# A change to a kernel

A Trainium2 kernel in raw Bass for eight cores. Each change is traced through the code before it is run; then its result is given, and at the end why.

## The inputs

From the reference program:

~~~python
kernel_name = 'mk_seq_preln_d1_jaxref_4096_1f4364'
def setup_inputs(seed: int = 0):
    np.random.seed(seed)
    _w = jnp.asarray
    def _L0_attn_setup():
        import jax, jax.numpy as jnp
        import numpy as np
        BLOCK_H = 32
        BLOCK_W = 32
        N_FEAT = 4096
        K_FEAT = 4096
        key = jax.random.key(seed)
        k1, k2, k3 = jax.random.split(key, 3)
        data = jax.random.normal(k1, (4, 1024, K_FEAT), dtype=jnp.float32)
        weight = jax.random.normal(k2, (N_FEAT, K_FEAT), dtype=jnp.float32) * 0.02
        nb, kb = (N_FEAT // BLOCK_H, K_FEAT // BLOCK_W)
        block_pattern = jax.random.randint(k3, (nb, kb), 0, 2, dtype=jnp.int32)
        mask = jnp.repeat(jnp.repeat(block_pattern, BLOCK_H, axis=0), BLOCK_W, axis=1)
        return {'data': data, 'weight': weight, 'mask': mask}
    _L0_attn_in = _L0_attn_setup()
    def _L0_ffn_setup():
        import jax, jax.numpy as jnp
        import numpy as np
        R = 16
        NUM_EXPERTS = 8
        TOP_K = 2
        LORA_ALPHA = 32
        SCALING = LORA_ALPHA / R
        key = jax.random.key(seed)
        ks = jax.random.split(key, 6)
        d_in, d_out = (4096, 4096)
        x = jax.random.normal(ks[0], (4, 2048, d_in), dtype=jnp.float32)
        W_base = jax.random.normal(ks[1], (d_out, d_in), dtype=jnp.float32) * 0.02
        b_base = jax.random.normal(ks[2], (d_out,), dtype=jnp.float32) * 0.02
        W_router = jax.random.normal(ks[3], (NUM_EXPERTS, d_in), dtype=jnp.float32) * 0.01
        A = jax.random.normal(ks[4], (NUM_EXPERTS, R, d_in), dtype=jnp.float32) * 0.02
        B = jax.random.normal(ks[5], (NUM_EXPERTS, d_out, R), dtype=jnp.float32) * 0.02
        return {'x': x, 'W_base': W_base, 'b_base': b_base, 'W_router': W_router, 'A': A, 'B': B}
    _L0_ffn_in = _L0_ffn_setup()
    _d = {
        "L0_attn_data": _L0_attn_in["data"],
        "L0_attn_weight": _L0_attn_in["weight"],
        "L0_attn_mask": _L0_attn_in["mask"],
        "L0_ffn_W_base": _L0_ffn_in["W_base"],
        "L0_ffn_b_base": _L0_ffn_in["b_base"],
        "L0_ffn_W_router": _L0_ffn_in["W_router"],
        "L0_ffn_A": _L0_ffn_in["A"],
        "L0_ffn_B": _L0_ffn_in["B"],
    }
    _x0 = _d["L0_attn_data"]
    _d["L0_attn_data"] = jax.random.normal(jax.random.fold_in(jax.random.key(seed), 1), (2, 4096, 4096), dtype=_x0.dtype)
    del _x0
    return _d
~~~

## The kernel

This version passes the check below.

~~~python
import numpy as np
import ml_dtypes
import concourse.bass as bass
import concourse.mybir as mybir
from concourse.bass_utils import run_bass_kernel_spmd
F32 = mybir.dt.float32
BF16 = mybir.dt.bfloat16
I32 = mybir.dt.int32
AF = mybir.ActivationFunctionType
ALU = mybir.AluOpType
AX = mybir.AxisListType
D = 4096
NT = 32
T = 1024
TC = T + 2
PC = 342
N_CORES = 8
NWB = 4
NXC = 16
NST = 4
def build_core_program():
    nc = bass.Bass("TRN2", target_bir_lowering=False, dynamic_dma_scratch_size=16384)
    xt_in = nc.dram_tensor("xt_in", [NT, 128, T], F32, kind="ExternalInput").ap()
    w1_in = nc.dram_tensor("w1_in", [NT, 128, D], F32, kind="ExternalInput").ap()
    mk_in = nc.dram_tensor("mk_in", [NT, 128, D], I32, kind="ExternalInput").ap()
    w2_in = nc.dram_tensor("w2_in", [NT, 128, D], F32, kind="ExternalInput").ap()
    a_in = nc.dram_tensor("a_in", [128, D], F32, kind="ExternalInput").ap()
    b_in = nc.dram_tensor("b_in", [128, D], F32, kind="ExternalInput").ap()
    cst_in = nc.dram_tensor("cst_in", [128, 580], F32, kind="ExternalInput").ap()
    yt_out = nc.dram_tensor("yt_out", [NT, 128, T], F32, kind="ExternalOutput").ap()
    from contextlib import ExitStack
    with ExitStack() as ctx:
        e = ctx.enter_context
        X = e(nc.sbuf_tensor([128, NT, TC], BF16))
        X1 = e(nc.sbuf_tensor([128, NT, TC], BF16))
        W = e(nc.sbuf_tensor([128, NWB, D], BF16))
        MK = e(nc.sbuf_tensor([128, 2, D], BF16))
        ms = e(nc.sbuf_tensor([128, 2, 128], BF16))
        mb = e(nc.sbuf_tensor([128, 2, 128], BF16))
        rbc = e(nc.sbuf_tensor([128, TC], F32))
        nbc = e(nc.sbuf_tensor([128, TC], F32))
        tt_ = e(nc.sbuf_tensor([128, TC], F32))
        uu_ = e(nc.sbuf_tensor([128, TC], F32))
        sq = e(nc.sbuf_tensor([128, 2, T], BF16))
        cst = e(nc.sbuf_tensor([128, 580], F32))
        wrs = e(nc.sbuf_tensor([128, NT, 32], BF16))
        onesb = e(nc.sbuf_tensor([128, 128], BF16))
        onesf = e(nc.sbuf_tensor([128, 128], F32))
        idb = e(nc.sbuf_tensor([128, 128], BF16))
        bdb = e(nc.sbuf_tensor([128, 128], BF16))
        pickb = e(nc.sbuf_tensor([128, 16], BF16))
        q32 = e(nc.sbuf_tensor([128, 16], F32))
        qr = e(nc.sbuf_tensor([128, 16], F32))
        q3 = e(nc.sbuf_tensor([128, 48], BF16))
        r3b = e(nc.sbuf_tensor([128, 128], BF16))
        eps = e(nc.sbuf_tensor([128, 1], F32))
        wsum = e(nc.sbuf_tensor([128, 8], F32))
        crb = e(nc.sbuf_tensor([128, 8], F32))
        ltok = e(nc.sbuf_tensor([128, 80], F32))
        tok = e(nc.sbuf_tensor([128, 64], F32))
        rt = e(nc.sbuf_tensor([128, 10, 64], F32))
        psl = [e(nc.psum_tensor(f"pslot{i}", [128, 1536], F32)) for i in range(2)]
        pS = e(nc.psum_tensor("pstat", [128, 512], F32))
        pM = e(nc.psum_tensor("pmisc", [128, 512], F32))
        x1flat = X1[:].rearrange("p a c -> p (a c)")
        xflat = X[:].rearrange("p a c -> p (a c)")
        ln2f = xflat[:, 0:8192].bitcast(F32)
        ln1f = x1flat[:, 16 * TC:16 * TC + 1024].bitcast(F32)
        ssb = [ln1f[:, 0:512], ln2f[:, 0:512]]
        bdf, idf = cst[:, 0:128], cst[:, 128:256]
        sel, pick = cst[:, 256:276], cst[:, 276:292]
        bias, wr32 = cst[:, 292:324], cst[:, 324:580]
        bp = xflat[:, 8192:8192 + D]
        hw = xflat[:, 12288:12288 + TC]
        cexp = xflat[:, 13824:13824 + T]
        yst = [xflat[:, 16384 + 2048 * i:16384 + 2048 * (i + 1)].bitcast(F32) for i in range(NST)]
        mean_t = tok[:, 0:8]
        rstd_t = q32[:, 0:8]
        nmr_t = q32[:, 8:16]
        var_t = tok[:, 24:32]
        sd_t = tok[:, 32:40]
        m2_t = tok[:, 40:48]
        mx_t = tok[:, 48:56]
        sc_t = tok[:, 56:64]
        sCst = e(nc.semaphore("consts_landed"))
        sX = [e(nc.semaphore(f"x_chunk{c}_landed")) for c in range(NXC)]
        sM = [e(nc.semaphore(f"mask_slot{i}_landed")) for i in range(2)]
        sW = [e(nc.semaphore(f"weight_slot{i}_landed")) for i in range(NWB)]
        sMh = [e(nc.semaphore(f"mask_tile1_half{h}_landed")) for h in range(2)]
        sWq = [[e(nc.semaphore(f"weight_tile{n}_quarter{q}_landed")) for q in range(4)] for n in (1, 2)]
        sBp = e(nc.semaphore("lora_b_landed"))
        sIni = e(nc.semaphore("vector_constants_ready"))
        sDv = e(nc.semaphore("vector_own_chain"))
        sRed = e(nc.semaphore("mask_tile_summed"))
        sBd = e(nc.semaphore("mask_blocks_summed"))
        sMk = e(nc.semaphore("weight_tile_masked"))
        sMq = e(nc.semaphore("weight_quarter_masked"))
        sSq = e(nc.semaphore("x_squares_ready"))
        sS1 = e(nc.semaphore("x_stats_matmuls_done"))
        sSc = e(nc.semaphore("stats_copied"))
        sLt = e(nc.semaphore("stats_turned"))
        sVr = e(nc.semaphore("variance_ready"))
        sSd = e(nc.semaphore("deviation_ready"))
        sSp = e(nc.semaphore("factors_split"))
        sFl = e(nc.semaphore("factors_flipped"))
        sRt = e(nc.semaphore("factor_rows_ready"))
        sBc = e(nc.semaphore("broadcast_matmuls_done"))
        sCa = e(nc.semaphore("broadcast_copied"))
        sP = e(nc.semaphore("first_product_tile_done"))
        sEv = e(nc.semaphore("first_product_psum_free"))
        sX1 = e(nc.semaphore("x1_tile_ready"))
        sQ1 = e(nc.semaphore("x1_squares_ready"))
        sS2 = e(nc.semaphore("x1_stats_matmuls_done"))
        sA = e(nc.semaphore("lora_a_done"))
        sAe = e(nc.semaphore("lora_a_psum_free"))
        sDf = e(nc.semaphore("router_difference_ready"))
        sEx = e(nc.semaphore("router_exp_ready"))
        sCx = e(nc.semaphore("combine_spread"))
        sCm = e(nc.semaphore("combine_turned"))
        sHw = e(nc.semaphore("lora_hw_ready"))
        sF = e(nc.semaphore("second_product_tile_done"))
        sFe = e(nc.semaphore("second_product_psum_free"))
        sY = e(nc.semaphore("out_tile_ready"))
        sSt = [e(nc.semaphore(f"out_slot{i}_stored")) for i in range(NST)]
        def piece(slot, c):
            return psl[slot][:, 512 * c:512 * c + PC]
        def pieces3(slot):
            return psl[slot][:].rearrange("p (b c) -> p b c", c=512)[:, :, 0:PC]
        def as3(ap):
            return ap.rearrange("p (b c) -> p b c", c=PC)
        def colsum(slot):
            return psl[slot][:, 1024 + 340:1024 + 341]
        def w_landed(i):
            return 16 * (i // NWB + (0 if i % NWB in (1, 2) else 1))
        def mask_landed(n):
            return 16 * (n // 2 + (0 if n % 2 == 1 else 1))
        def prog_sync(y):
            y.dma_start(cst[:], cst_in).then_inc(sCst, 16)
            for n in range(NT - 1):
                y.wait_ge(sY, n + 1)
                y.dma_start(yt_out[n], yst[n % NST][:, 0:T]).then_inc(sSt[n % NST], 16)
            last = NT - 1
            for i, (lo, hi) in enumerate(((684, 1024), (0, 342), (342, 684))):
                y.wait_ge(sY, last + 1 + i)
                y.dma_start(yt_out[last][:, lo:hi], yst[last % NST][:, lo:hi]).then_inc(sSt[last % NST], 16)
            for i in range(NST):
                y.wait_ge(sSt[i], 16 * (NT // NST + (2 if i == last % NST else 0)))
        def prog_pool(g):
            def load_mask(n):
                if n >= 2:
                    g.wait_ge(sRed, n - 1)
                g.dma_start(MK[:, n % 2, :], mk_in[n], max_dma_last_dim=8192).then_inc(sM[n % 2], 16)
            def load_w1(n):
                if n >= NWB:
                    g.wait_ge(sP, n - NWB + 1)
                g.dma_start(W[:, n % NWB, :], w1_in[n], max_dma_last_dim=8192).then_inc(sW[n % NWB], 16)
            def load_x(c):
                g.dma_start(X[:, 2 * c:2 * c + 2, 0:T], xt_in[2 * c:2 * c + 2].rearrange("a p t -> p a t"),
                            max_dma_last_dim=8192).then_inc(sX[c], 16)
            load_mask(0)
            load_w1(0)
            for c in range(NXC):
                load_x(c)
            for n in (1, 2):
                if n == 1:
                    for h in range(2):
                        half = slice(2048 * h, 2048 * (h + 1))
                        g.dma_start(MK[:, 1, half], mk_in[1, :, half], max_dma_last_dim=8192).then_inc(sMh[h], 16)
                else:
                    load_mask(n)
                for q in range(4):
                    g.dma_start(W[:, n, 1024 * q:1024 * (q + 1)], w1_in[n, :, 1024 * q:1024 * (q + 1)],
                                max_dma_last_dim=8192).then_inc(sWq[n - 1][q], 16)
            for n in range(3, NT):
                load_mask(n)
                load_w1(n)
            g.wait_ge(sP, NT - NWB + 1)
            g.dma_start(W[:, NT % NWB, :], a_in, max_dma_last_dim=8192).then_inc(sW[NT % NWB], 16)
            for n in range(NT):
                i = NT + 1 + n
                if i - NWB < NT:
                    g.wait_ge(sP, i - NWB + 1)
                elif i - NWB == NT:
                    g.wait_ge(sA, 1)
                else:
                    g.wait_ge(sF, i - NWB - NT)
                g.dma_start(W[:, i % NWB, :], w2_in[n], max_dma_last_dim=8192).then_inc(sW[i % NWB], 16)
                if n == 2:
                    g.wait_ge(sP, NT)
                    g.dma_start(bp, b_in, max_dma_last_dim=8192).then_inc(sBp, 16)
        def prog_scalar(a):
            for kt in range(NT):
                a.wait_ge(sX[kt // 2], 16)
                if kt >= 2:
                    a.wait_ge(sS1, kt - 1)
                a.activation(sq[:, kt % 2, :], X[:, kt, 0:T], AF.Square).then_inc(sSq, 1)
            def sums_out(r):
                a.activation(ssb[r], pS[:], AF.Copy).then_inc(sSc, 1)
            def deviation(r):
                a.wait_ge(sVr, r + 1)
                a.activation(sd_t, var_t, AF.Sqrt, bias=eps[:]).then_inc(sSd, 1)
            def copy_factors(r):
                for i, (bc, bank) in enumerate(((rbc, pS), (rbc, pM), (nbc, pS), (nbc, pM))):
                    a.wait_ge(sBc, 4 * r + i + 1)
                    a.activation(bc[:, 512 * (i % 2):512 * (i % 2 + 1)], bank[:], AF.Copy).then_inc(sCa, 1)
            a.wait_ge(sS1, NT)
            sums_out(0)
            deviation(0)
            copy_factors(0)
            for n in range(NT):
                a.wait_ge(sX1, n + 1)
                if n < 2:
                    a.wait_ge(sS1, NT)
                else:
                    a.wait_ge(sS2, 2 * (n // 2))
                a.activation(sq[:, n % 2, :], X1[:, n, 0:T], AF.Square).then_inc(sQ1, 1)
            a.wait_ge(sS2, NT)
            sums_out(1)
            deviation(1)
            a.wait_ge(sDf, 1)
            a.activation(rt[:, 5, :], rt[:, 4, :], AF.Exp).then_inc(sEx, 1)
            copy_factors(1)
        def prog_vector(v):
            dv = 0
            def own(ins):
                nonlocal dv
                ins.then_inc(sDv, 1)
                dv += 1
                v.wait_ge(sDv, dv)
            def reduce_mask(n):
                m = MK[:, n % 2, :]
                v.wait_ge(sM[n % 2], mask_landed(n))
                own(v.tensor_tensor(m[:, 0:2048], m[:, 0:2048], m[:, 2048:4096], op=ALU.add))
                own(v.tensor_tensor(m[:, 0:1024], m[:, 0:1024], m[:, 1024:2048], op=ALU.add))
                own(v.tensor_tensor(m[:, 0:512], m[:, 0:512], m[:, 512:1024], op=ALU.add))
                own(v.tensor_tensor(m[:, 0:256], m[:, 0:256], m[:, 256:512], op=ALU.add))
                if n >= 2:
                    v.wait_ge(sBd, n - 1)
                v.tensor_tensor(ms[:, n % 2, :], m[:, 0:128], m[:, 128:256], op=ALU.add).then_inc(sRed, 1)
            def reduce_half(h):
                m = MK[:, 1, 2048 * h:2048 * (h + 1)]
                v.wait_ge(sMh[h], 16)
                own(v.tensor_tensor(m[:, 0:1024], m[:, 0:1024], m[:, 1024:2048], op=ALU.add))
                own(v.tensor_tensor(m[:, 0:512], m[:, 0:512], m[:, 512:1024], op=ALU.add))
                own(v.tensor_tensor(m[:, 0:256], m[:, 0:256], m[:, 256:512], op=ALU.add))
                own(v.tensor_tensor(m[:, 0:128], m[:, 0:128], m[:, 128:256], op=ALU.add))
            def compare_quarters(n):
                v.wait_ge(sBd, n + 1)
                if n == 2:
                    v.wait_ge(sMk, 1)
                own(v.tensor_single_scalar(mb[:, n % 2, :], (psl[1][:, 1024:1152] if n == 1 else pM[:, 0:128]),
                                           0.0, op=ALU.is_gt))
            def mask_quarters(n, quarters):
                mbn = mb[:, n % 2, :].rearrange("p (k j) -> p k j", j=4)
                for q in quarters:
                    v.wait_ge(sWq[n - 1][q], 16)
                    w4 = W[:, n, 1024 * q:1024 * (q + 1)].rearrange("p (k r j) -> p k r j", k=8, j=4)
                    v.tensor_tensor(w4, w4, mbn[:, 8 * q:8 * (q + 1)].unsqueeze(2).broadcast_to([128, 8, 32, 4]),
                                    op=ALU.mult).then_inc(sMq, 1)
            def mask_weights(n):
                v.wait_ge(sBd, n + 1)
                if n in (3, 4):
                    v.wait_ge(sMq, 4 * (n - 2))
                elif n >= 5:
                    v.wait_ge(sMk, n - 3)
                own(v.tensor_single_scalar(mb[:, n % 2, :], pM[:, 0:128], 0.0, op=ALU.is_gt))
                v.wait_ge(sW[n % NWB], w_landed(n))
                w4 = W[:, n % NWB, :].rearrange("p (k r j) -> p k r j", k=NT, j=4)
                v.tensor_tensor(w4, w4,
                                mb[:, n % 2, :].rearrange("p (k j) -> p k j", j=4).unsqueeze(2)
                                .broadcast_to([128, NT, 32, 4]),
                                op=ALU.mult).then_inc(sMk, 1)
            def variance(r):
                v.wait_ge(sLt, r + 1)
                if r == 1:
                    own(v.tensor_copy(crb[:], pM[:, 128:136]))
                own(v.tensor_copy(ltok[:], pM[:, 0:80]))
                lt3 = ltok[:].rearrange("p (t c) -> p t c", c=10)
                own(v.tensor_copy(mean_t, lt3[:, :, 8]))
                own(v.tensor_tensor(m2_t, mean_t, mean_t, op=ALU.mult))
                v.tensor_tensor(var_t, lt3[:, :, 9], m2_t, op=ALU.subtract).then_inc(sVr, 1)
            def factors(r):
                v.wait_ge(sSd, r + 1)
                own(v.reciprocal(rstd_t, sd_t))
                own(v.scalar_tensor_tensor(nmr_t, mean_t, -1.0, rstd_t, op0=ALU.mult, op1=ALU.mult))
                own(v.tensor_copy(q3[:, 0:16], q32[:]))
                own(v.tensor_tensor(qr[:], q32[:], q3[:, 0:16], op=ALU.subtract))
                own(v.tensor_copy(q3[:, 16:32], qr[:]))
                own(v.tensor_tensor(qr[:], qr[:], q3[:, 16:32], op=ALU.subtract))
                v.tensor_copy(q3[:, 32:48], qr[:]).then_inc(sSp, 1)
            def factor_rows(r):
                v.wait_ge(sFl, r + 1)
                v.tensor_copy(r3b[0:48, :], pM[0:48, 256:384]).then_inc(sRt, 1)
            def evict1_psum(n):
                slot = n % 2
                v.wait_ge(sP, n + 1)
                if n >= 1:
                    v.wait_ge(sX1, n)
                own(v.scalar_tensor_tensor(uu_[:, 0:T], nbc[:, 0:T], colsum(slot), X[:, n, 0:T],
                                           op0=ALU.mult, op1=ALU.add))
                v.tensor_tensor(as3(tt_[:]), pieces3(slot), as3(rbc[:]), op=ALU.mult).then_inc(sEv, 1)
            def evict1_sum(n):
                v.wait_ge(sEv, n + 1)
                v.tensor_tensor(X1[:, n, 0:T], tt_[:, 0:T], uu_[:, 0:T], op=ALU.add).then_inc(sX1, 1)
            v.memset(onesf[:], 1.0)
            v.memset(onesb[:], 1.0)
            v.memset(wrs[:], 1.0)
            v.memset(eps[:], 1e-5)
            v.memset(rbc[:], 0.0)
            v.memset(X[:, :, T:TC], 1.0)
            own(v.memset(X1[:, :, T:TC], 1.0))
            v.wait_ge(sCst, 16)
            v.tensor_copy(bdb[:], bdf).then_inc(sIni, 1)
            v.tensor_copy(idb[:], idf)
            v.tensor_copy(pickb[:], pick)
            own(v.tensor_copy(wrs[:, :, 0:8], wr32.rearrange("p (k c) -> p k c", c=8)))
            v.tensor_reduce(wsum[:], wrs[:, :, 0:8].rearrange("p k c -> p c k"), axis=AX.X,
                            op=ALU.add).then_inc(sIni, 1)
            reduce_mask(0)
            mask_weights(0)
            reduce_half(0)
            variance(0)
            reduce_half(1)
            v.tensor_tensor(ms[:, 1, :], MK[:, 1, 0:128], MK[:, 1, 2048:2176], op=ALU.add).then_inc(sRed, 1)
            compare_quarters(1)
            mask_quarters(1, (0,))
            factors(0)
            mask_quarters(1, (1, 2, 3))
            factor_rows(0)
            v.wait_ge(sCa, 4)
            evict1_psum(0)
            reduce_mask(2)
            compare_quarters(2)
            mask_quarters(2, (0, 1, 2, 3))
            evict1_sum(0)
            evict1_psum(1)
            evict1_sum(1)
            reduce_mask(3)
            for n in range(2, NT + 1):
                if n >= 3:
                    evict1_psum(n - 1)
                    evict1_sum(n - 1)
                if n + 1 < NT:
                    mask_weights(n + 1)
                if n + 2 < NT:
                    reduce_mask(n + 2)
            variance(1)
            factors(1)
            lt3 = ltok[:].rearrange("p (t c) -> p t c", c=10)
            def r3(i):
                return rt[:, i, :].rearrange("p (t c) -> p t c", c=8)
            def over_e(ap):
                return ap.unsqueeze(2).broadcast_to([128, 8, 8])
            own(v.tensor_tensor(r3(0), crb[:].unsqueeze(1).broadcast_to([128, 8, 8]), over_e(mean_t), op=ALU.mult))
            own(v.tensor_tensor(r3(1), lt3[:, :, 0:8], r3(0), op=ALU.subtract))
            own(v.tensor_tensor(r3(2), r3(1), over_e(rstd_t), op=ALU.mult))
            own(v.tensor_reduce(mx_t, r3(2), axis=AX.X, op=ALU.max))
            v.tensor_tensor(r3(4), r3(2), over_e(mx_t), op=ALU.subtract).then_inc(sDf, 1)
            own(v.tensor_tensor(r3(3), r3(2), over_e(mx_t), op=ALU.is_equal))
            own(v.scalar_tensor_tensor(rt[:, 6, :], rt[:, 3, :], -1e30, rt[:, 2, :], op0=ALU.mult, op1=ALU.add))
            own(v.tensor_reduce(m2_t, r3(6), axis=AX.X, op=ALU.max))
            own(v.tensor_tensor(r3(7), r3(6), over_e(m2_t), op=ALU.is_equal))
            own(v.tensor_tensor(r3(8), r3(3), r3(7), op=ALU.add))
            factor_rows(1)
            v.wait_ge(sEx, 1)
            own(v.tensor_tensor(r3(9), r3(5), r3(8), op=ALU.mult))
            own(v.tensor_reduce(sc_t, r3(9), axis=AX.X, op=ALU.add))
            own(v.reciprocal(var_t, sc_t))
            own(v.scalar_tensor_tensor(sc_t, var_t, 2.0, sd_t, op0=ALU.mult, op1=ALU.mult))
            own(v.tensor_tensor(r3(0), r3(9), over_e(sc_t), op=ALU.mult))
            v.tensor_copy(cexp.rearrange("p (t c r) -> p t c r", c=8, r=16),
                          r3(0).unsqueeze(3).broadcast_to([128, 8, 8, 16])).then_inc(sCx, 1)
            v.wait_ge(sA, 1)
            v.wait_ge(sCa, 8)
            own(v.tensor_tensor(as3(tt_[:]), pieces3(0), as3(rbc[:]), op=ALU.mult))
            v.scalar_tensor_tensor(uu_[:, 0:T], nbc[:, 0:T], colsum(0), tt_[:, 0:T],
                                   op0=ALU.mult, op1=ALU.add).then_inc(sAe, 1)
            v.wait_ge(sAe, 1)
            v.memset(hw[:, T:TC], 0.0)
            v.wait_ge(sCm, 1)
            v.tensor_tensor(hw[:, 0:512], uu_[:, 0:512], pS[:], op=ALU.mult)
            v.tensor_tensor(hw[:, 512:T], uu_[:, 512:T], pM[:], op=ALU.mult).then_inc(sHw, 1)
            for n in range(NT - 1):
                slot = (n + 1) % 2
                v.wait_ge(sF, n + 1)
                if n >= 1:
                    v.wait_ge(sY, n)
                else:
                    v.wait_ge(sHw, 1)
                own(v.scalar_tensor_tensor(uu_[:, 0:T], nbc[:, 0:T], colsum(slot), X1[:, n, 0:T],
                                           op0=ALU.mult, op1=ALU.add))
                v.tensor_tensor(as3(tt_[:]), pieces3(slot), as3(rbc[:]), op=ALU.mult).then_inc(sFe, 1)
                v.wait_ge(sFe, n + 1)
                if n >= NST:
                    v.wait_ge(sSt[n % NST], 16 * (n // NST))
                v.scalar_tensor_tensor(yst[n % NST][:, 0:T], tt_[:, 0:T], bias[:, n:n + 1], uu_[:, 0:T],
                                       op0=ALU.add, op1=ALU.add).then_inc(sY, 1)
            n = NT - 1
            slot = (n + 1) % 2
            v.wait_ge(sSt[n % NST], 16 * (n // NST))
            v.wait_ge(sF, NT)
            v.wait_ge(sY, n)
            own(v.scalar_tensor_tensor(uu_[:, 0:T], nbc[:, 0:T], colsum(slot), X1[:, n, 0:T],
                                       op0=ALU.mult, op1=ALU.add))
            for i, (c, lo, hi) in enumerate(((2, 684, 1024), (0, 0, 342), (1, 342, 684))):
                v.wait_ge(sF, NT + i)
                own(v.tensor_tensor(tt_[:, lo:hi], piece(slot, c)[:, 0:hi - lo], rbc[:, lo:hi], op=ALU.mult))
                v.scalar_tensor_tensor(yst[n % NST][:, lo:hi], tt_[:, lo:hi], bias[:, n:n + 1], uu_[:, lo:hi],
                                       op0=ALU.add, op1=ALU.add).then_inc(sY, 1)
        def prog_tensor(t):
            def lhs(i, kt):
                return W[:, i % NWB, 128 * kt:128 * (kt + 1)]
            def mm3(slot, i, kt, src, start, stop):
                for c in range(3):
                    ins = t.matmul(piece(slot, c), lhs(i, kt), src[:, kt, PC * c:PC * (c + 1)],
                                   start=start, stop=stop, skip_group_check=True)
                return ins
            def block_sums(n):
                t.wait_ge(sRed, n + 1)
                if n == 1:
                    t.wait_ge(sMk, 1)
                elif n in (2, 3):
                    t.wait_ge(sMq, 4 * (n - 1))
                elif n >= 4:
                    t.wait_ge(sMk, n - 2)
                t.matmul(psl[1][:, 1024:1152] if n == 1 else pM[:, 0:128], bdb[:], ms[:, n % 2, :],
                         start=True, stop=True, skip_group_check=True).then_inc(sBd, 1)
            def stat4(lw, src, b, kt, first, last):
                for q in range(4):
                    mov = src[:, kt, 512 * q:512 * (q + 1)] if q < 2 else sq[:, b, 512 * (q - 2):512 * (q - 1)]
                    ins = t.matmul(pS[32 * q:32 * (q + 1), :], lw if q < 2 else onesb[:, 0:32], mov,
                                   start=first, stop=last, skip_group_check=True)
                return ins
            def turn_stats(r):
                t.wait_ge(sSc, r + 1)
                lt = pM[:, 0:80].rearrange("p (h b c) -> p h b c", h=2, c=10)
                for b in range(4):
                    ins = t.matmul(lt[:, :, b, :], ssb[r][:, 128 * b:128 * (b + 1)],
                                   sel.rearrange("p (h c) -> p h c", c=10),
                                   start=(b == 0), stop=(b == 3), skip_group_check=True)
                ins.then_inc(sLt, 1)
            def flip(r):
                t.wait_ge(sSp, r + 1)
                t.matmul(pM[0:48, 256:384], q3[:, 0:48], idb[:], start=True, stop=True,
                         skip_group_check=True).then_inc(sFl, 1)
            def broadcast(r, s):
                if s == 0:
                    t.wait_ge(sRt, r + 1)
                for h, bank in ((0, pS), (1, pM)):
                    if s == 1:
                        t.wait_ge(sCa, 4 * r + h + 1)
                    for b in range(4):
                        i = 8 * s + 4 * h + b
                        ins = t.matmul(bank[:, 128 * b:128 * (b + 1)], pickb[0:48, i:i + 1].broadcast_to([48, 128]),
                                       r3b[0:48, :], start=(b == 0), stop=(b == 3), skip_group_check=True)
                    ins.then_inc(sBc, 1)
            t.wait_ge(sIni, 1)
            block_sums(0)
            t.wait_ge(sMk, 1)
            for c in range(NXC):
                t.wait_ge(sX[c], 16)
                for kt in (2 * c, 2 * c + 1):
                    ins = mm3(0, 0, kt, X, kt == 0, kt == NT - 1)
                if c == NXC - 1:
                    ins.then_inc(sP, 1)
                for kt in (2 * c, 2 * c + 1):
                    t.wait_ge(sSq, kt + 1)
                    stat4(onesb[:, 0:32], X, kt % 2, kt, kt == 0, kt == NT - 1).then_inc(sS1, 1)
            turn_stats(0)
            block_sums(1)
            for n in range(1, NT):
                slot = n % 2
                if n >= 3:
                    t.wait_ge(sMk, n - 1)
                if n >= 2:
                    t.wait_ge(sEv, n - 1)
                for kt in range(NT):
                    if n < 3 and kt % 8 == 0:
                        t.wait_ge(sMq, 4 * (n - 1) + kt // 8 + 1)
                    ins = mm3(slot, n, kt, X, kt == 0, kt == NT - 1)
                    if n == 1 and kt == 6:
                        flip(0)
                    if n == 1 and kt == 10:
                        broadcast(0, 0)
                    if n == 1 and kt == 14:
                        broadcast(0, 1)
                    if n == 1 and kt == 29:
                        t.wait_ge(sCa, 4)
                        block_sums(2)
                    if n >= 2 and n + 1 < NT and kt == (22 if n < 7 else 8):
                        block_sums(n + 1)
                    if n >= 2 and n % 2 == 0 and kt == 20:
                        for m in (n - 2, n - 1):
                            t.wait_ge(sQ1, m + 1)
                            stat4(wrs[:, m, :], X1, m % 2, m, m == 0, False).then_inc(sS2, 1)
                ins.then_inc(sP, 1)
            t.wait_ge(sW[NT % NWB], w_landed(NT))
            t.wait_ge(sEv, NT - 1)
            for kt in range(NT):
                if kt == NT - 1:
                    t.wait_ge(sX1, NT)
                ins = mm3(0, NT, kt, X1, kt == 0, kt == NT - 1)
                if kt == 1:
                    t.wait_ge(sIni, 2)
                    t.matmul(pM[:, 128:136], onesf[:], wsum[:], start=True, stop=True, skip_group_check=True)
                if kt == 14:
                    for m in (NT - 2, NT - 1):
                        t.wait_ge(sQ1, m + 1)
                        stat4(wrs[:, m, :], X1, m % 2, m, False, m == NT - 1).then_inc(sS2, 1)
                if kt == 19:
                    turn_stats(1)
            ins.then_inc(sA, 1)
            for n in range(NT):
                i = NT + 1 + n
                slot = (n + 1) % 2
                t.wait_ge(sW[i % NWB], w_landed(i))
                if n == 0:
                    t.wait_ge(sEv, NT)
                elif n == 1:
                    t.wait_ge(sAe, 1)
                    t.wait_ge(sCx, 1)
                    t.wait_ge(sCa, 8)
                    for tt in range(8):
                        bank = pS if tt < 4 else pM
                        ins = t.matmul(bank[:, 128 * (tt % 4):128 * (tt % 4 + 1)], cexp[:, 128 * tt:128 * (tt + 1)],
                                       idb[:], start=(tt % 4 == 0), stop=(tt % 4 == 3), skip_group_check=True)
                    ins.then_inc(sCm, 1)
                else:
                    t.wait_ge(sFe, n - 1)
                def lora_b(m, c):
                    return t.matmul(piece((m + 1) % 2, c), bp[:, 128 * m:128 * (m + 1)],
                                    hw[:, PC * c:PC * (c + 1)], start=False, stop=True, skip_group_check=True)
                if n < NT - 1:
                    for kt in range(NT):
                        mm3(slot, i, kt, X1, kt == 0, False)
                        if n == 0 and kt == 3:
                            flip(1)
                        if n == 0 and kt == 8:
                            broadcast(1, 0)
                        if n == 0 and kt == 13:
                            broadcast(1, 1)
                        if n == 1 and kt == 20:
                            t.wait_ge(sBp, 16)
                            t.wait_ge(sHw, 1)
                            for c in range(3):
                                ins = lora_b(0, c)
                            ins.then_inc(sF, 1)
                    if n >= 1:
                        for c in range(3):
                            ins = lora_b(n, c)
                        ins.then_inc(sF, 1)
                else:
                    for c in (2, 0, 1):
                        for kt in range(NT):
                            t.matmul(piece(slot, c), lhs(i, kt), X1[:, kt, PC * c:PC * (c + 1)],
                                     start=(kt == 0), stop=False, skip_group_check=True)
                        lora_b(n, c).then_inc(sF, 1)
        with nc.Block() as blk:
            @blk.gpsimd
            def _(g):
                prog_pool(g)
            @blk.sync
            def _(s):
                prog_sync(s)
            @blk.vector
            def _(v):
                prog_vector(v)
            @blk.scalar
            def _(a):
                prog_scalar(a)
            @blk.tensor
            def _(t):
                prog_tensor(t)
    return nc
def _turn_features(m):
    return m.reshape(NT, 4, 32, -1).transpose(0, 2, 1, 3).reshape(D, -1)
def _lay_square(w):
    wt = _turn_features(_turn_features(w).T)
    return np.ascontiguousarray(
        wt.reshape(NT, 128, NT, 128).transpose(2, 1, 0, 3)).reshape(NT, 128, D)
def _lay_mask(m):
    mt = _turn_features(m.T)
    return np.ascontiguousarray(
        mt.reshape(NT, 128, NT, 4, 32).transpose(2, 1, 4, 0, 3)).reshape(NT, 128, D)
def _consts():
    p = np.arange(128)
    idf = np.eye(128, dtype=np.float32)
    bd = (p[:, None] % 4 == p[None, :] % 4).astype(np.float32)
    sel = np.zeros((128, 2, 10), dtype=np.float32)
    for h in range(2):
        for c in range(8):
            sel[32 * h + c, h, c] = 1.0
        sel[32 * h + 8, h, 8] = 1.0 / D
        sel[64 + 32 * h + 8, h, 9] = 1.0 / D
    pick = np.zeros((128, 16), dtype=np.float32)
    for k in range(48):
        pick[k, k % 16] = 1.0
    return bd, idf, sel.reshape(128, 20), pick
def kernel(L0_attn_data, L0_attn_weight, L0_attn_mask, L0_ffn_W_base,
           L0_ffn_b_base, L0_ffn_W_router, L0_ffn_A, L0_ffn_B):
    x2d = np.asarray(L0_attn_data, dtype=np.float32).reshape(8192, D)
    consts = _consts()
    a_t = _turn_features(np.asarray(L0_ffn_A, dtype=np.float32).reshape(128, D).T)
    b_t = _turn_features(np.asarray(L0_ffn_B, dtype=np.float32).transpose(1, 0, 2).reshape(D, 128))
    r_t = _turn_features(np.asarray(L0_ffn_W_router, dtype=np.float32).T)
    bias = _turn_features(np.asarray(L0_ffn_b_base, dtype=np.float32).reshape(D, 1))
    shared = dict(
        w1_in=_lay_square(np.asarray(L0_attn_weight, dtype=np.float32)),
        mk_in=_lay_mask(np.asarray(L0_attn_mask, dtype=np.int32)),
        w2_in=_lay_square(np.asarray(L0_ffn_W_base, dtype=np.float32)),
        a_in=np.ascontiguousarray(a_t.reshape(NT, 128, 128).transpose(1, 0, 2)).reshape(128, D),
        b_in=np.ascontiguousarray(b_t.T),
        cst_in=np.concatenate(consts + (bias.reshape(NT, 128).T,
                                        r_t.reshape(NT, 128, 8).transpose(1, 0, 2).reshape(128, NT * 8)), axis=1))
    nc = build_core_program()
    in_maps = []
    for c in range(N_CORES):
        m = dict(shared)
        m["xt_in"] = np.ascontiguousarray(_turn_features(x2d[T * c:T * (c + 1), :].T)).reshape(NT, 128, T)
        in_maps.append(m)
    res = run_bass_kernel_spmd(nc, in_maps, core_ids=list(range(N_CORES)))
    out = np.empty((N_CORES * T, D), dtype=np.float32)
    for c, r in enumerate(res.results):
        yt = np.asarray(r["yt_out"]).reshape(NT, 32, 4, T).transpose(0, 2, 1, 3).reshape(D, T)
        out[T * c:T * (c + 1)] = yt.T
    return out.reshape(2, 4096, 4096)
~~~

## The check

Each version is built for the chip and then run in the instruction-level simulator with its race detector on. The run must end, and the outputs must be finite and agree with the reference within bounds. A version can fail by a data race, a semaphore race, a deadlock, NaN or inf, wrong values, a read of memory that it has not written, or a refusal by the build. The simulator fills memory that was never written with NaN and refuses most reads of bytes that still belong to an earlier tile.

## Change 1, to the kernel above

~~~diff
--- before.py
+++ after.py
@@ -17,7 +17,9 @@
 N_CORES = 8
 NWB = 4
 NXC = 16
-NST = 4
+NST = 2
+NR = 3
+NV = 18
 def build_core_program():
     nc = bass.Bass("TRN2", target_bir_lowering=False, dynamic_dma_scratch_size=16384)
     xt_in = nc.dram_tensor("xt_in", [NT, 128, T], F32, kind="ExternalInput").ap()
@@ -63,20 +65,20 @@
         pS = e(nc.psum_tensor("pstat", [128, 512], F32))
         pM = e(nc.psum_tensor("pmisc", [128, 512], F32))
         x1flat = X1[:].rearrange("p a c -> p (a c)")
-        xflat = X[:].rearrange("p a c -> p (a c)")
-        ln2f = xflat[:, 0:8192].bitcast(F32)
+        mkflat = MK[:].rearrange("p a c -> p (a c)")
+        sqflat = sq[:].rearrange("p a c -> p (a c)")
         ln1f = x1flat[:, 16 * TC:16 * TC + 1024].bitcast(F32)
-        ssb = [ln1f[:, 0:512], ln2f[:, 0:512]]
+        ssb = [ln1f[:, 0:512], mkflat[:, 0:1024].bitcast(F32)]
         bdf, idf = cst[:, 0:128], cst[:, 128:256]
         sel, pick = cst[:, 256:276], cst[:, 276:292]
         bias, wr32 = cst[:, 292:324], cst[:, 324:580]
-        bp = xflat[:, 8192:8192 + D]
-        hw = xflat[:, 12288:12288 + TC]
-        cexp = xflat[:, 13824:13824 + T]
-        yst = [xflat[:, 16384 + 2048 * i:16384 + 2048 * (i + 1)].bitcast(F32) for i in range(NST)]
+        bp = mkflat[:, D:2 * D]
+        yst = [mkflat[:, 2048 * i:2048 * (i + 1)].bitcast(F32) for i in range(NST)]
+        cexp = sqflat[:, 0:T]
+        hw = sqflat[:, 2 * T - TC:2 * T]
         mean_t = tok[:, 0:8]
         rstd_t = q32[:, 0:8]
-        nmr_t = q32[:, 8:16]
+        nmean_t = q32[:, 8:16]
         var_t = tok[:, 24:32]
         sd_t = tok[:, 32:40]
         m2_t = tok[:, 40:48]
@@ -118,6 +120,8 @@
         sCx = e(nc.semaphore("combine_spread"))
         sCm = e(nc.semaphore("combine_turned"))
         sHw = e(nc.semaphore("lora_hw_ready"))
+        sXv = e(nc.semaphore("x1_tile_centred_by_vector"))
+        sXg = e(nc.semaphore("x1_tile_centred_by_gpsimd"))
         sF = e(nc.semaphore("second_product_tile_done"))
         sFe = e(nc.semaphore("second_product_psum_free"))
         sY = e(nc.semaphore("out_tile_ready"))
@@ -128,19 +132,22 @@
             return psl[slot][:].rearrange("p (b c) -> p b c", c=512)[:, :, 0:PC]
         def as3(ap):
             return ap.rearrange("p (b c) -> p b c", c=PC)
+        def halves2(slot):
+            return psl[slot][:, 0:T]
         def colsum(slot):
             return psl[slot][:, 1024 + 340:1024 + 341]
         def w_landed(i):
             return 16 * (i // NWB + (0 if i % NWB in (1, 2) else 1))
         def mask_landed(n):
             return 16 * (n // 2 + (0 if n % 2 == 1 else 1))
+        LAST = ((0, 512), (512, 768), (768, 1024))
         def prog_sync(y):
             y.dma_start(cst[:], cst_in).then_inc(sCst, 16)
             for n in range(NT - 1):
                 y.wait_ge(sY, n + 1)
                 y.dma_start(yt_out[n], yst[n % NST][:, 0:T]).then_inc(sSt[n % NST], 16)
             last = NT - 1
-            for i, (lo, hi) in enumerate(((684, 1024), (0, 342), (342, 684))):
+            for i, (lo, hi) in enumerate(LAST):
                 y.wait_ge(sY, last + 1 + i)
                 y.dma_start(yt_out[last][:, lo:hi], yst[last % NST][:, lo:hi]).then_inc(sSt[last % NST], 16)
             for i in range(NST):
@@ -188,6 +195,10 @@
                 if n == 2:
                     g.wait_ge(sP, NT)
                     g.dma_start(bp, b_in, max_dma_last_dim=8192).then_inc(sBp, 16)
+                if n in (3, 4, 5):
+                    g.wait_ge(sCa, 8)
+                    for kt in range(NV + 5 * (n - 3), min(NV + 5 * (n - 2), NT)):
+                        g.tensor_tensor(X[:, kt, 0:T], X1[:, kt, 0:T], nbc[:, 0:T], op=ALU.add).then_inc(sXg, 1)
         def prog_scalar(a):
             for kt in range(NT):
                 a.wait_ge(sX[kt // 2], 16)
@@ -282,7 +293,7 @@
             def factors(r):
                 v.wait_ge(sSd, r + 1)
                 own(v.reciprocal(rstd_t, sd_t))
-                own(v.scalar_tensor_tensor(nmr_t, mean_t, -1.0, rstd_t, op0=ALU.mult, op1=ALU.mult))
+                own(v.tensor_single_scalar(nmean_t, mean_t, -1.0, op=ALU.mult))
                 own(v.tensor_copy(q3[:, 0:16], q32[:]))
                 own(v.tensor_tensor(qr[:], q32[:], q3[:, 0:16], op=ALU.subtract))
                 own(v.tensor_copy(q3[:, 16:32], qr[:]))
@@ -296,17 +307,18 @@
                 v.wait_ge(sP, n + 1)
                 if n >= 1:
                     v.wait_ge(sX1, n)
-                own(v.scalar_tensor_tensor(uu_[:, 0:T], nbc[:, 0:T], colsum(slot), X[:, n, 0:T],
-                                           op0=ALU.mult, op1=ALU.add))
-                v.tensor_tensor(as3(tt_[:]), pieces3(slot), as3(rbc[:]), op=ALU.mult).then_inc(sEv, 1)
+                v.scalar_tensor_tensor(as3(tt_[:]), as3(nbc[:]), colsum(slot), pieces3(slot),
+                                       op0=ALU.mult, op1=ALU.add).then_inc(sEv, 1)
+                v.wait_ge(sEv, n + 1)
+                own(v.tensor_tensor(uu_[:, 0:T], tt_[:, 0:T], rbc[:, 0:T], op=ALU.mult))
             def evict1_sum(n):
-                v.wait_ge(sEv, n + 1)
-                v.tensor_tensor(X1[:, n, 0:T], tt_[:, 0:T], uu_[:, 0:T], op=ALU.add).then_inc(sX1, 1)
+                v.tensor_tensor(X1[:, n, 0:T], uu_[:, 0:T], X[:, n, 0:T], op=ALU.add).then_inc(sX1, 1)
             v.memset(onesf[:], 1.0)
             v.memset(onesb[:], 1.0)
             v.memset(wrs[:], 1.0)
             v.memset(eps[:], 1e-5)
             v.memset(rbc[:], 0.0)
+            v.memset(nbc[:], 0.0)
             v.memset(X[:, :, T:TC], 1.0)
             own(v.memset(X1[:, :, T:TC], 1.0))
             v.wait_ge(sCst, 16)
@@ -344,6 +356,9 @@
                     mask_weights(n + 1)
                 if n + 2 < NT:
                     reduce_mask(n + 2)
+            def centre(lo, hi):
+                for kt in range(lo, hi):
+                    v.tensor_tensor(X[:, kt, 0:T], X1[:, kt, 0:T], nbc[:, 0:T], op=ALU.add).then_inc(sXv, 1)
             variance(1)
             factors(1)
             lt3 = ltok[:].rearrange("p (t c) -> p t c", c=10)
@@ -372,14 +387,16 @@
                           r3(0).unsqueeze(3).broadcast_to([128, 8, 8, 16])).then_inc(sCx, 1)
             v.wait_ge(sA, 1)
             v.wait_ge(sCa, 8)
-            own(v.tensor_tensor(as3(tt_[:]), pieces3(0), as3(rbc[:]), op=ALU.mult))
-            v.scalar_tensor_tensor(uu_[:, 0:T], nbc[:, 0:T], colsum(0), tt_[:, 0:T],
+            v.scalar_tensor_tensor(as3(tt_[:]), as3(nbc[:]), colsum(0), pieces3(0),
                                    op0=ALU.mult, op1=ALU.add).then_inc(sAe, 1)
             v.wait_ge(sAe, 1)
+            own(v.tensor_tensor(uu_[:, 0:T], tt_[:, 0:T], rbc[:, 0:T], op=ALU.mult))
+            centre(0, 3)
+            v.wait_ge(sCm, 1)
             v.memset(hw[:, T:TC], 0.0)
-            v.wait_ge(sCm, 1)
             v.tensor_tensor(hw[:, 0:512], uu_[:, 0:512], pS[:], op=ALU.mult)
             v.tensor_tensor(hw[:, 512:T], uu_[:, 512:T], pM[:], op=ALU.mult).then_inc(sHw, 1)
+            centre(3, 8)
             for n in range(NT - 1):
                 slot = (n + 1) % 2
                 v.wait_ge(sF, n + 1)
@@ -387,25 +404,30 @@
                     v.wait_ge(sY, n)
                 else:
                     v.wait_ge(sHw, 1)
-                own(v.scalar_tensor_tensor(uu_[:, 0:T], nbc[:, 0:T], colsum(slot), X1[:, n, 0:T],
-                                           op0=ALU.mult, op1=ALU.add))
-                v.tensor_tensor(as3(tt_[:]), pieces3(slot), as3(rbc[:]), op=ALU.mult).then_inc(sFe, 1)
-                v.wait_ge(sFe, n + 1)
+                if n < NR:
+                    v.scalar_tensor_tensor(as3(tt_[:]), as3(nbc[:]), colsum(slot), pieces3(slot),
+                                           op0=ALU.mult, op1=ALU.add).then_inc(sFe, 1)
+                    v.wait_ge(sFe, n + 1)
+                    own(v.tensor_tensor(uu_[:, 0:T], tt_[:, 0:T], rbc[:, 0:T], op=ALU.mult))
+                else:
+                    v.tensor_tensor(uu_[:, 0:T], halves2(slot), rbc[:, 0:T], op=ALU.mult).then_inc(sFe, 1)
+                    v.wait_ge(sFe, n + 1)
                 if n >= NST:
                     v.wait_ge(sSt[n % NST], 16 * (n // NST))
-                v.scalar_tensor_tensor(yst[n % NST][:, 0:T], tt_[:, 0:T], bias[:, n:n + 1], uu_[:, 0:T],
+                v.scalar_tensor_tensor(yst[n % NST][:, 0:T], uu_[:, 0:T], bias[:, n:n + 1], X1[:, n, 0:T],
                                        op0=ALU.add, op1=ALU.add).then_inc(sY, 1)
+                if n == 0:
+                    centre(8, 13)
+                elif n == 1:
+                    centre(13, NV)
             n = NT - 1
             slot = (n + 1) % 2
             v.wait_ge(sSt[n % NST], 16 * (n // NST))
-            v.wait_ge(sF, NT)
             v.wait_ge(sY, n)
-            own(v.scalar_tensor_tensor(uu_[:, 0:T], nbc[:, 0:T], colsum(slot), X1[:, n, 0:T],
-                                       op0=ALU.mult, op1=ALU.add))
-            for i, (c, lo, hi) in enumerate(((2, 684, 1024), (0, 0, 342), (1, 342, 684))):
+            for i, (lo, hi) in enumerate(LAST):
                 v.wait_ge(sF, NT + i)
-                own(v.tensor_tensor(tt_[:, lo:hi], piece(slot, c)[:, 0:hi - lo], rbc[:, lo:hi], op=ALU.mult))
-                v.scalar_tensor_tensor(yst[n % NST][:, lo:hi], tt_[:, lo:hi], bias[:, n:n + 1], uu_[:, lo:hi],
+                own(v.tensor_tensor(uu_[:, lo:hi], halves2(slot)[:, lo:hi], rbc[:, lo:hi], op=ALU.mult))
+                v.scalar_tensor_tensor(yst[n % NST][:, lo:hi], uu_[:, lo:hi], bias[:, n:n + 1], X1[:, n, lo:hi],
                                        op0=ALU.add, op1=ALU.add).then_inc(sY, 1)
         def prog_tensor(t):
             def lhs(i, kt):
@@ -415,6 +437,10 @@
                     ins = t.matmul(piece(slot, c), lhs(i, kt), src[:, kt, PC * c:PC * (c + 1)],
                                    start=start, stop=stop, skip_group_check=True)
                 return ins
+            def mm2(slot, i, kt, start):
+                for h in range(2):
+                    t.matmul(halves2(slot)[:, 512 * h:512 * (h + 1)], lhs(i, kt), X[:, kt, 512 * h:512 * (h + 1)],
+                             start=start, stop=False, skip_group_check=True)
             def block_sums(n):
                 t.wait_ge(sRed, n + 1)
                 if n == 1:
@@ -530,9 +556,19 @@
                 def lora_b(m, c):
                     return t.matmul(piece((m + 1) % 2, c), bp[:, 128 * m:128 * (m + 1)],
                                     hw[:, PC * c:PC * (c + 1)], start=False, stop=True, skip_group_check=True)
+                def lora_b_at(m, lo, hi):
+                    return t.matmul(halves2((m + 1) % 2)[:, lo:hi], bp[:, 128 * m:128 * (m + 1)], hw[:, lo:hi],
+                                    start=False, stop=True, skip_group_check=True)
                 if n < NT - 1:
                     for kt in range(NT):
-                        mm3(slot, i, kt, X1, kt == 0, False)
+                        if n < NR:
+                            mm3(slot, i, kt, X1, kt == 0, False)
+                        else:
+                            if n == NR and kt < NV:
+                                t.wait_ge(sXv, kt + 1)
+                            elif n == NR:
+                                t.wait_ge(sXg, kt + 1 - NV)
+                            mm2(slot, i, kt, kt == 0)
                         if n == 0 and kt == 3:
                             flip(1)
                         if n == 0 and kt == 8:
@@ -545,16 +581,20 @@
                             for c in range(3):
                                 ins = lora_b(0, c)
                             ins.then_inc(sF, 1)
-                    if n >= 1:
+                    if 1 <= n < NR:
                         for c in range(3):
                             ins = lora_b(n, c)
                         ins.then_inc(sF, 1)
+                    elif n >= NR:
+                        for h in range(2):
+                            ins = lora_b_at(n, 512 * h, 512 * (h + 1))
+                        ins.then_inc(sF, 1)
                 else:
-                    for c in (2, 0, 1):
+                    for lo, hi in LAST:
                         for kt in range(NT):
-                            t.matmul(piece(slot, c), lhs(i, kt), X1[:, kt, PC * c:PC * (c + 1)],
+                            t.matmul(halves2(slot)[:, lo:hi], lhs(i, kt), X[:, kt, lo:hi],
                                      start=(kt == 0), stop=False, skip_group_check=True)
-                        lora_b(n, c).then_inc(sF, 1)
+                        lora_b_at(n, lo, hi).then_inc(sF, 1)
         with nc.Block() as blk:
             @blk.gpsimd
             def _(g):
~~~

### Trace

1. The hunks in order.
 - Constants: `NST` 4 to 2, new `NR = 3`, `NV = 18`.
 - Views: `ssb[1]`, `bp`, `yst` move from `X` to `MK`; `cexp`, `hw` move to `sq`; `nmr_t` becomes `nmean_t` in `q32[:, 8:16]`.
 - Semaphores: `sXv`, `sXg` added, two `sSt` dropped.
 - Helpers: `halves2` (columns 0:1024 of a slot, banks 0 and 1), `LAST`; `prog_sync` stores the last tile by `LAST`.
 - Pool: 14 centring adds into `X`.
 - Vector: `factors`, `evict1_psum`, `evict1_sum`, memset of `nbc`, `centre`, the LoRA-A eviction, the output loop and the last tile.
 - Tensor: `mm2`, `lora_b_at`, `X` as moving operand from n = 3, last tile by `LAST`.

2. Algebra. `nbc` now holds -mean and `rbc` rstd. `evict1_psum` forms `nbc*colsum + pieces3`, then multiplies by `rbc`, giving rstd*(xW - mean*sum W). `evict1_sum` adds X. `sc_t` still carries `sd_t`, so the LoRA term survives the later multiplication by rstd. The centred tiles give the same product without a column sum. The values agree with the old form.

3. Operands of `v.scalar_tensor_tensor(as3(tt_[:]), as3(nbc[:]), colsum(slot), pieces3(slot)`. One tensor input is in PSUM, and the scalar is a PSUM pointer. The Trainium skill's PSUM page allows one PSUM tensor input to VectorE and does not count pointer scalars. All three shapes are 128 x 3 x 342. Columns 1024 and 1025 of `nbc` come from `v.memset(nbc[:], 0.0)`, so none is unwritten.

4. `evict1` order. Trip 0: `sCa` 4 precedes it; `tt_` is written with `sEv` to 1, `v.wait_ge(sEv, n + 1)` orders the read, and `own` orders `uu_` before `evict1_sum`. Trip 1: `sX1 >= 1` closes the rewrite of `uu_`, and trip 0's `own` closes that of `tt_`. Trip 31 repeats this. The PSUM slot is released after its only reader, so `sEv` is still truthful.

5. Does `ssb[1]` (mkflat 0:1024) land on a live mask? `sums_out(1)` waits `sS2` 32, which follows `sQ1` 32 and `sX1` 32. Vector issued and waited on the steps of `reduce_mask(30)`, the last user of mask slot 0, long before tile 31's `sX1`. Its reader `turn_stats(1)` precedes `sLt` 2, which `variance(1)` waits on, so `yst[0]` follows it as well.

6. `bp` is mkflat 4096:8192, mask slot 1. Its load follows `g.wait_ge(sP, NT)`. `sP` 32 needs tile 31's `sMk`, which needs `sBd` 32 and hence `sRed` 32. The slot is idle by then. `yst` occupies 0:4096, disjoint from `bp`.

7. `cexp` is sqflat 0:1024 and `hw` is 1022:2048, so elements 1022 and 1023 are shared. Can `hw` overwrite an unread `cexp`? Both `hw` products and the memset now come after `v.wait_ge(sCm, 1)`, and `sCm` rides on the last matmul that reads `cexp`. The older `sq` readers end with `sS2` 32. The start byte, 2044, is a multiple of the element size.

8. Centring on VectorE. `centre(0, 3)` follows `sA` 1 and `sCa` 8. `sA` is after every first-product matmul on `X`, and TensorE completes matmuls in program order. Tiles 0-2, 3-7, 8-12 and 13-17 total 18, meeting `t.wait_ge(sXv, kt + 1)` for kt 0..17.

9. Centring on GpSimd. The trips give tiles 18-22, 23-27 and 28-31, so `sXg` ends at 14; kt 31 waits for 31 + 1 - 18 = 14. `sCa` 8 follows `sBc` 8, `sRt` 2 and all X1 writes, so `X1`, `nbc` and the old `X` are settled. Operands are SBUF only.

10. Is there a cycle? Pool n = 3 waits `sA` 1, n = 4 `sF` 1, n = 5 `sF` 2. Both `sF` counts come from TensorE n = 1, which needs `sCx`, `sAe`, `sHw`, `sBp`; `b_in` is issued at pool n = 2. TensorE n = 3 wants `sXv` 18, which VectorE reaches after `sF` 2. No wait points back at n = 3, so the chain ends.

11. Output slots. For n = 2, `sSt[0] >= 16`; for n = 31, `sSt[1] >= 240`, from the 15 stores of tiles 1, 3, ..., 29. At the end slot 0 wants 256 (16 stores) and slot 1 wants 288 (15 + 3). The counts match. In trip n >= 3 `uu_` is read only after `sFe` n + 1 and rewritten only after `sY` n.

12. PSUM of `mm2`. At n = 3 the slot is 0 and `sFe` 2 says tile 1 has left it. The two halves fill banks 0 and 1, each with one starting matmul at kt 0 and a closing `lora_b_at`. Tile 4 uses slot 1 while VectorE reads slot 0; the banks differ.

13. The last tile, n = 31, slot 0. `LAST = ((0, 512), (512, 768), (768, 1024))`. Bytes per partition are 0:2048, 2048:3072 and 3072:4096. The first piece is bank 0; the second and third are both bank 1. Formerly the pieces were `piece(slot, c)` for c = 2, 0, 1, three different banks.

14. Does the third piece's start spoil the second's sums? The second has had its `lora_b_at` before the third begins, so clearing the bank's bits loses no pending accumulation. The values are safe on this count.

15. Is the read of piece 2 ordered against the writes of piece 3? TensorE ends piece 2 with `lora_b_at(n, lo, hi).then_inc(sF, 1)`, taking `sF` to 33, and goes straight to `t.matmul(halves2(slot)[:, lo:hi], lhs(i, kt), X[:, kt, lo:hi]` for 768:1024. Nothing in the `LAST` loop waits on VectorE. VectorE passes `v.wait_ge(sF, NT + i)` at 33 and reads `halves2(slot)[:, 512:768]` in bank 1, all 128 partitions. Piece 3 has 33 matmuls of 256 columns still to stream into the same bank and quadrants.

16. Could VectorE be out of the way by chance? It took piece 1 at `sF` 32 and has only two operations of 512 columns to do while 33 matmuls of piece 2 run, so it is waiting or nearly so when `sF` reaches 33. The overlap with piece 3 is expected on the ordinary schedule. The Trainium skill's PSUM page says that disjoint columns of one bank and quadrant still collide between TensorE writes and VectorE reads. Piece 1 beside piece 2 is harmless (bank 0 against bank 1), and piece 3's read has no matmul after it.

17. Weighing. The moved buffers, counts and centring hand-offs all close. One place stays open: the last tile's second piece is read from bank 1 of slot 0 while the third piece is accumulated into that bank, with no wait between. The forecast is a PSUM bank conflict near the end of the run, reported as a race; with collisions unmodelled, the values would come out right.

Verdict before the run: it fails with a data race (chance of passing: 13 in 100).

### Result

The version failed with a data race.

~~~text
PsumBankConflict: PSUM bank conflict (core 0): DVE READ(pslot0) and the earlier PE WRITE(pslot0) both use PSUM bank 1, partitions 0-31, and nothing orders them: the earlier instruction is PE instruction #5739 and engine DVE is only synchronized with PE instructions through #5718.
Prior Instruction I-7778 :  PE Matmult out=[dt.float32@pslot0_set+768:[[1536, 128], [1, 256]]] in=[dt.bfloat16@X_43_set+21288:[[32832, 128], [1, 256]], dt.bfloat16@W_45_set+2560:[[16384, 128], [1, 128]]] start_tensor_calc=False stop_tensor_calc=False tile_size=(128, 128) tile_position=(0, 0) 
Current Instruction I-1486 : DVE TensorTensor out=[dt.float32@uu__52_set+512:[[1026, 128], [1, 256]]] in=[dt.float32@pslot0_set+512:[[1536, 128], [1, 256]], dt.float32@rbc_49_set+512:[[1026, 128], [1, 256]]] op=AluOpType.mult  update:S[vector_own_chain]++1
~~~

## Trying a fix

Step 15 found it: the DVE read at `pslot0` offset 512 is piece 2, the PE write at 768 (#5739) is piece 3, and DVE is ordered only through #5718. Piece 3 needs its own bank; slot 0's bank 2 is idle, so the three-way split survives.

~~~diff
--- before.py
+++ after.py
@@ -135,4 +135,7 @@
         def halves2(slot):
             return psl[slot][:, 0:T]
+        def own_bank(slot, lo, hi):
+            at = 256 if lo >= 768 else 0
+            return psl[slot][:, lo + at:hi + at]
         def colsum(slot):
             return psl[slot][:, 1024 + 340:1024 + 341]
@@ -427,5 +430,5 @@
             for i, (lo, hi) in enumerate(LAST):
                 v.wait_ge(sF, NT + i)
-                own(v.tensor_tensor(uu_[:, lo:hi], halves2(slot)[:, lo:hi], rbc[:, lo:hi], op=ALU.mult))
+                own(v.tensor_tensor(uu_[:, lo:hi], own_bank(slot, lo, hi), rbc[:, lo:hi], op=ALU.mult))
                 v.scalar_tensor_tensor(yst[n % NST][:, lo:hi], uu_[:, lo:hi], bias[:, n:n + 1], X1[:, n, lo:hi],
                                        op0=ALU.add, op1=ALU.add).then_inc(sY, 1)
@@ -558,5 +561,5 @@
                                     hw[:, PC * c:PC * (c + 1)], start=False, stop=True, skip_group_check=True)
                 def lora_b_at(m, lo, hi):
-                    return t.matmul(halves2((m + 1) % 2)[:, lo:hi], bp[:, 128 * m:128 * (m + 1)], hw[:, lo:hi],
+                    return t.matmul(own_bank((m + 1) % 2, lo, hi), bp[:, 128 * m:128 * (m + 1)], hw[:, lo:hi],
                                     start=False, stop=True, skip_group_check=True)
                 if n < NT - 1:
@@ -593,5 +596,5 @@
                     for lo, hi in LAST:
                         for kt in range(NT):
-                            t.matmul(halves2(slot)[:, lo:hi], lhs(i, kt), X[:, kt, lo:hi],
+                            t.matmul(own_bank(slot, lo, hi), lhs(i, kt), X[:, kt, lo:hi],
                                      start=(kt == 0), stop=False, skip_group_check=True)
                         lora_b_at(n, lo, hi).then_inc(sF, 1)
~~~

Piece 3 goes to columns 1024:1280, bank 2 of slot 0, in its matmuls, its LoRA matmul and its read; pieces 1 and 2 keep banks 0 and 1. Bank 2 was last read for tile 1, before `sFe` 2. Halves at 0 and 512 are unshifted, and no semaphore count changes. The main risk is a second fault elsewhere in the change that this late conflict does not rule out, such as the values, compared only after the run ends. Chance of passing: 91 in 100.

The patched version passed the check.

The run confirms that the order error is gone and that the outputs are within bounds with piece 3 in bank 2; the patched version was not run on a chip. The patch cures the fault without an added wait, since each piece now has a bank of its own. The overlap of reads and matmuls and the three-way split are kept. The four hunks were tested only together. A bank of its own is not the only cure: a wait by TensorE for VectorE's read of piece 2, before piece 3's first matmul, would order the two as well.

## Why change 1 failed

Between a TensorE write and a VectorE read, the rule goes by bank and 32-partition quadrant, not by bytes; it comes from the Trainium skill's PSUM page. Before the change, `piece(slot, c)` for c = 2, 0, 1 gave each piece its own bank, so no wait was needed. A chip would be harmed if the accesses overlap: `PSUM_COLLISION`, and mostly wrong data for the read.

The trace in hindsight. The forecast was right. Step 15 decided it, with steps 13 and 16 giving the banks and the timing, and those three hold.

Step 17's "with collisions unmodelled, the values would come out right" was not run.

The pass of the patched version supports, for the simulator, the moved buffers, the `hw` and `cexp` overlap, the centring counts and the absence of a cycle, since it keeps all of them. No second fault was named.

To carry over. When an output tile's pieces are recut so that one is read while the next is accumulated, work out each piece's PSUM bank: two pieces in one 512-column fp32 bank that share a 32-partition quadrant conflict even on disjoint columns unless a wait separates the read from the next matmul.
